# A change to a kernel

A Trainium2 kernel in raw Bass. Each change is traced through the code before it is run; then its result is given, and at the end why.

## The inputs

From the reference program:

~~~python
kernel_name = 'mk_lm_tower_d1_tok_ids512_r4_e4caa2'
~~~

The reference program's inputs, by name, type and shape:

~~~text
x: int32 [8, 256]
L0_tok_pos_table: float32 [512, 128]
L0_tok_nest_table: float32 [16, 128]
L0_tok_seg_table: float32 [8, 128]
L0_tok_W: float32 [384, 128]
L0_attn_W1: float32 [512, 128]
L0_attn_b1: float32 [512]
L0_attn_ln_g: float32 [128]
L0_attn_ln_b: float32 [128]
L0_attn_W2: float32 [128, 128]
L0_attn_b2: float32 [128]
L0_ffn_expert_weights: float32 [1024, 2]
L0_ffn_expert_indices: int32 [1024, 2]
L0_ffn_w1: float32 [8, 128, 512]
L0_ffn_w2: float32 [8, 512, 128]
~~~

## The kernel

This version passes the check below. Parts that the changes do not touch are left out, as marked.

~~~python
import concourse.bass as bass
from concourse import mybir
from contextlib import ExitStack
F32, BF16, I32 = mybir.dt.float32, mybir.dt.bfloat16, mybir.dt.int32
ALU = mybir.AluOpType
ACT = mybir.ActivationFunctionType
P = 128
B, S, D = 8, 256, 128
CH = S // P
NC = B * CH
H, HD = 8, 16
NEST, SEG = 16, 8
PIECES = ((0, 0), (0, 1), (1, 0), (0, 2), (1, 1), (2, 0))
MOVES = tuple(tuple((slot, tuple(side for side in range(2) if pair[side] == piece))
                    for slot, pair in enumerate(PIECES) if piece in pair) for piece in range(3))
NMOVES = sum(len(moves) for moves in MOVES)
KS = HD * len(PIECES)
SC = S + P
HALVES = ((0, 2, 4, 6), (1, 3, 5, 7))
E, FF = 8, 512
FC = FF // P
TM = 1024
MC = TM // P
TOPK = 2
NA = TM * TOPK
NB = (NA + E * (P - 1)) // P
ROW = D + 2
NOBODY = 1 << 20
EPS = 1e-5
PR = 8
RING = 4
LOOPED = NB // RING * RING
AHEAD = 4
R = AHEAD
GR = AHEAD + 2
def build(nc, x, pos_table, nest_table, seg_table, tok_W, W1, b1, ln_g, ln_b, W2, b2, route_w, route_e, w1, w2, out):
    ctx = ExitStack()
    with ctx:
        def sb(name, shape, dt=F32):
            return ctx.enter_context(nc.sbuf_tensor(name, shape, dt))
        def pb(name):
            return ctx.enter_context(nc.psum_tensor(name, [P, 512], F32))
        def sem(name):
            return ctx.enter_context(nc.semaphore(name))
        ident = sb("ident", [P, P])
# ... lines 46 to 60 left out
        PW = sb("PW", [P, CH, D])
# ... lines 62 to 78 left out
        h_all = sb("h_all", [P, NC, D])
        STAT_X, STAT_O, STAT_H = range(3)
        bst = sb("bst", [P, 2, 3, CH, 6])
        mv = sb("mv", [P, 2, 3, CH, 2])
        ve = sb("ve", [P, 2, 3, CH])
        rstd = sb("rstd", [P, 2, 3, CH])
        mhalf = sb("mhalf", [P, 3, CH])
# ... lines 86 to 124 left out
        xb = sb("xb", [P, NB, ROW])
        xbT = sb("xbT", [P, NB * P])
        def scan_row(n, dt=F32):
            v = xbT[0:B, S * n:S * (n + 1)]
            return v if dt == F32 else v.bitcast(dt)
# ... lines 130 to 138 left out
        slots_dram = nc.dram_tensor("slots_dram", (NB * P, ROW), F32, kind="Internal").ap()
        y_dram = nc.dram_tensor("y_dram", (NA, D), F32, kind="Internal").ap()
        bank = [pb(f"bank{i}") for i in range(8)]
        SCORE, PROJ, OUTC, OTB, XB = (0, 1, 2, 3), bank[4], bank[5], bank[6], bank[7]
        names = """ids_in small_in cols_in attnw_in bias_in pos_in rts_in w2_in ident0 ident_ready sel0 sel_ready upper0 upper_ready
        consts rows idx_ready o_cnt c_cnt del dep low nst sgi sgf code_ready tab0 rows_reordered tr_ps tabs_ready w1t_ps w1t_ready pw_ps pw_ready raw0 raw_ready
        pc1 pc2 pc3 pieces_ready code_ps onehot_ready embed_ps h_ready bst_s mv_s ve_s rstd_s xn_ready xt_ps xt_ready
        qk_ps qk_ready gv_ps g_ready v_ready p1_s r1_s p2_s p3_s scores_ps probs_ready masked av_done ot_ready o_ps
        xo_ready xot_ps xa_ready z_ready y_ps h2_ready stored vz
        e_f chosen_s restart_s ranked counted prefix_ps prefix_ready rnd blocks_s slots_ready owner_ready
        xb0 slots_cleared rows_meta xm_ready scattered xbt_ps xbt_ready
        hid_ps hid_ready ye_ps yw_ready ysum_ready out_ready"""
        s = {n: sem(n) for n in names.split()}
        w1_in = [sem(f"w1_in{i}") for i in range(RING)]
        y_out = [sem(f"y_out{i}") for i in range(RING)]
        XB_PARTS = [(n, min(4, NB - n)) for n in range(0, NB, 4)]
        xb_in = [sem(f"xb_in{i}") for i in range(len(XB_PARTS))]
        yb_in = [sem(f"yb_in{i}") for i in range(MC // 2)]
        stk = [sem(f"stacks_in{i}") for i in range(R)]
        def parts(step):
            return [n for n, b, count in ((STAT_X, step + AHEAD, B), (STAT_O, step - 1, B), (STAT_H, step - 3, TM // S)) if 0 <= b < count]
        block = ctx.enter_context(nc.Block())
        @block.sync
        def _(sp):
            sp.dma_start(ids[:, :], x).then_inc(s["ids_in"], 16)
            sp.dma_start(nest_sb[:, :], nest_table).then_inc(s["small_in"], 16)
            sp.dma_start(seg_sb[:, :], seg_table).then_inc(s["small_in"], 16)
# ... lines 166 to 178 left out
            def stack(b):
                q = b % 2
                if b >= R:
                    sp.wait_ge(s["scores_ps"], 4 * (b - R + 1))
                for piece in range(3):
                    sp.wait_ge(s[("p1_s", "p2_s", "p3_s")[piece]], b + 1)
                    for slot, sides in MOVES[piece]:
                        row = stacks[HD * slot:HD * (slot + 1), b % R, :, :, :]
                        if len(sides) == 2:
                            sp.dma_start(row, qkp[piece][:, q, :, :]).then_inc(stk[b % R], 16)
                        else:
                            sp.dma_start(row[:, :, sides[0], :], qkp[piece][:, q, sides[0], :]).then_inc(stk[b % R], 16)
            def store(b):
                sp.wait_ge(s["h2_ready"], b + 1)
                sp.dma_start(out[b].rearrange("(c p) d -> p c d", p=P), h_all[:, CH * b:CH * b + CH, :]).then_inc(s["stored"], 16)
            sp.wait_ge(s["xb0"], 2)
            sp.dma_start(slots_dram.rearrange("(i p) n -> p i n", p=P), xb[:, :, :]).then_inc(s["slots_cleared"], 16)
            for b in range(B):
                stack(b)
# ... lines 198 to 202 left out
            def stage(i, q, first):
                if not first:
                    sp.wait_ge(s["hid_ps"], i - RING + 1)
                e = sp.value_load(owner[0:1, bass.ds(i, 1)], min_val=0, max_val=E - 1)
                sp.dma_start(w1s[q][:, :], w1[bass.ds(e, 1)].rearrange("a p f -> (a p) f")).then_inc(w1_in[q], 16)
# ... lines 208 to 210 left out
            for b in range(TM // S, B - 1):
                store(b)
            sp.wait_ge(s["scattered"], 16 * MC * TOPK)
            for j, (n, m) in enumerate(XB_PARTS):
                sp.dma_start(xb[:, n:n + m, :], slots_dram[P * n:P * (n + m), :].rearrange("(i p) n -> p i n", p=P)).then_inc(xb_in[j], 16)
            store(B - 1)
            with sp.Fori(RING, LOOPED, RING) as i:
# ... lines 218 to 221 left out
            for q in range(RING):
                sp.wait_ge(y_out[q], 16 * len(range(q, NB, RING)))
            for j in range(MC // 2):
                n = 2 * j
                sp.dma_start(yb[:, n:n + 2, :, :], y_dram[TOPK * P * n:TOPK * P * (n + 2), :].rearrange("(c p k) d -> p c k d", p=P, k=TOPK)).then_inc(yb_in[j], 16)
            for n in range(0, MC, 2):
                sp.wait_ge(s["out_ready"], n // 2 + 1)
# ... lines 229 to 231 left out
        def _(pool):
            g = nc.gpsimd
            g.memset(ident[:, :], 0.0).then_inc(s["ident0"], 1)
            g.memset(sel[:, :, :, :], 0.0).then_inc(s["sel0"], 1)
            g.memset(upper[:, :], 1.0).then_inc(s["upper0"], 1)
            pool.wait_ge(s["ident0"], 1)
            g.affine_select(out=ident[:, :], in_=ident[:, :], compare_op=ALU.not_equal, fill=1.0, base=0,
                            pattern=[[-1, P]], channel_multiplier=1).then_inc(s["ident_ready"], 1)
            g.iota(rowi[:, :], pattern=[[0, 1]], base=0, channel_multiplier=1).then_inc(s["rows"], 1)
            pool.wait_ge(s["sel0"], 1)
            v = sel[:, :, :, :].rearrange("k t b (q r) -> k t b q r", r=32)
            for t in range(2):
                for r in range(3):
                    g.memset(v[:, t, :, r, 16 * t:16 * t + (NEST, SEG)[t]], 1.0).then_inc(s["sel0"], 1)
            pool.wait_ge(s["sel0"], 7)
            for t in range(2):
                g.affine_select(out=sel[:, t, :, :], in_=sel[:, t, :, :], compare_op=ALU.is_equal, fill=0.0, base=0,
                                pattern=[[1, B], [0, P]], channel_multiplier=-1).then_inc(s["sel_ready"], 1)
            g.memset(vpad[:, :, :, :, :], 0.0).then_inc(s["vz"], 1)
            pool.wait_ge(s["upper0"], 1)
            g.affine_select(out=upper[:, :], in_=upper[:, :], compare_op=ALU.is_gt, fill=0.0, base=0,
                            pattern=[[1, P]], channel_multiplier=-1).then_inc(s["upper_ready"], 1)
            g.memset(xb[:, :, :], 0.0).then_inc(s["xb0"], 1)
            pool.wait_ge(s["xb0"], 1)
            g.memset(xb[:, :, D:D + 1].bitcast(I32), NOBODY).then_inc(s["xb0"], 1)
            g.iota(block_no[:, :, :], pattern=[[1, NB], [0, E]], base=0, channel_multiplier=0, allow_small_or_imprecise_dtypes=True).then_inc(s["rows"], 1)
            g.iota(xrow[:, :, :, D:D + 1].bitcast(I32), pattern=[[TOPK * P, MC], [1, TOPK], [0, 1]], base=0, channel_multiplier=TOPK).then_inc(s["rows_meta"], 1)
            pool.wait_ge(s["rts_in"], 32)
            g.tensor_copy(xrow[:, :, :, D + 1:D + 2], rw[:, :, :]).then_inc(s["rows_meta"], 1)
            def root(step):
                pool.wait_ge(s["ve_s"], step + AHEAD + 1)
                q, n = step % 2, parts(step)
                lo, hi = n[0], n[-1] + 1
                g.tensor_tensor(rstd[:, q, lo:hi, :], ve[:, q, lo:hi, :], mhalf[:, lo:hi, :], ALU.pow).then_inc(s["rstd_s"], 1)
            def mask(b, n):
                G = 4 * b + n
                pool.wait_ge(s["probs_ready"], G + 1)
                a = probs[:, G % PR, :, 0:2 * P]
                g.affine_select(out=a, in_=a, compare_op=ALU.is_ge, fill=0.0, base=0,
                                pattern=[[0, 2], [0, 2], [1, P]], channel_multiplier=-1).then_inc(s["masked"], 1)
            def gated(b):
                pool.wait_ge(s["xa_ready"], b + 1)
                if b:
                    pool.wait_ge(s["y_ps"], b)
                g.tensor_tensor(z[:, :], xa[:, :], gate[:, b % GR, :], ALU.mult).then_inc(s["z_ready"], 1)
            def scatter(n):
                c, k = n // TOPK, n % TOPK
                pool.wait_ge(s["xm_ready"], c + 1)
                if n == 0:
                    pool.wait_ge(s["slots_ready"], 1)
                    pool.wait_ge(s["slots_cleared"], 16)
                    pool.wait_ge(s["rows_meta"], 2)
                g.indirect_dma_start(slots_dram, bass.IndirectOffsetOnAxis(ap=slot[:, n:n + 1].bitcast(mybir.dt.uint32), axis=0),
                                     xrow[:, c, k, :], None).then_inc(s["scattered"], 16)
            pool.wait_ge(s["consts"], 1)
            for step in range(-AHEAD, 0):
                root(step)
            mask(0, 0)
            sent = 0
            for b in range(B + 2):
                if b < B:
                    mask(b, 1)
                    mask(b, 2)
                if b >= 2:
                    gated(b - 2)
                if b < B:
                    mask(b, 3)
                if parts(b):
                    root(b)
                if b + 1 < B:
                    mask(b + 1, 0)
                while sent < min(2 * TOPK * max(b - 3, 0), MC * TOPK, 3 * max(b - 3, 0)):
                    scatter(sent)
                    sent += 1
            while sent < MC * TOPK:
                scatter(sent)
                sent += 1
            assert sent == MC * TOPK
            def scatter_y(i, q):
                pool.wait_ge(s["yw_ready"], i + 1)
                number = xb[:, i, D:D + 1]
                g.indirect_dma_start(y_dram, bass.IndirectOffsetOnAxis(ap=number.bitcast(mybir.dt.uint32), axis=0),
                                     yw[q][:, :], None, bounds_check=NA - 1, oob_is_err=False).then_inc(y_out[q], 16)
            for i in range(NB):
                scatter_y(i, i % RING)
        @block.scalar
        def _(act):
# ... lines 319 to 335 left out
            a.activation(W1T[:, 1:3, :].rearrange("p k (r h) -> p k r h", h=H),
                         PROJ[:, P:3 * P].rearrange("p (k h r) -> p k r h", k=2, h=H), ACT.Copy).then_inc(s["w1t_ready"], 1)
            a.activation(W2T[:, :], OUTC[:, 0:D], ACT.Copy).then_inc(s["w1t_ready"], 1)
            act.wait_ge(s["tabs_ready"], 1)
            act.wait_ge(s["vz"], 1)
            def evac_x(b):
                act.wait_ge(s["xt_ps"], b + 1)
                if b >= 2:
                    act.wait_ge(s["gv_ps"], b - 1)
                a.activation(xT[:, b % 2, :], XB[:, S:2 * S], ACT.Copy).then_inc(s["xt_ready"], 1)
            def project(b):
                q = b % 2
                act.wait_ge(s["qk_ps"], b + 1)
                if b >= 2:
                    act.wait_ge(s["p3_s"], b - 1)
                for side in range(2):
                    a.activation(qk[:, q, side, :], PROJ[:, side * S:side * S + S], ACT.Silu,
                                 bias=(q_col, k_col)[side]).then_inc(s["qk_ready"], 1)
            def gate_v(b):
                q = b % R
                act.wait_ge(s["gv_ps"], b + 1)
                if b >= R:
                    act.wait_ge(s["av_done"], 2 * (b - R + 1))
                if b >= GR:
                    act.wait_ge(s["z_ready"], b - GR + 1)
                a.activation(gate[:, b % GR, :], PROJ[:, 0:S], ACT.Silu, bias=gate_col).then_inc(s["g_ready"], 1)
                src = PROJ[:, S:2 * S].rearrange("p (c j e r) -> p c j e r", c=CH, e=2, r=HD)
                for e in range(2):
                    a.activation(vpad[:, q, :, e::2, HD * e:HD * e + HD], src[:, :, :, e, :], ACT.Silu).then_inc(s["v_ready"], 1)
            def silu(b, n):
                G = 4 * b + n
                act.wait_ge(s["scores_ps"], G + 1)
                if G >= PR:
                    act.wait_ge(s["av_done"], (G - PR) // 2 + 1)
                i = 2 * (G % 2)
                for k in range(2):
                    last = a.activation(probs[:, G % PR, k, :], bank[SCORE[i + k]][:, 0:SC], ACT.Silu, scale=HD ** -0.5)
                last.then_inc(s["probs_ready"], 1)
            def evac_o(b):
                act.wait_ge(s["av_done"], 2 * b + 2)
                if b:
                    act.wait_ge(s["o_ps"], b)
                a.activation(oT[:, :], OTB[:, 0:S], ACT.Copy).then_inc(s["ot_ready"], 1)
            def affine(b):
                act.wait_ge(s["xot_ps"], b + 1)
                if b:
                    act.wait_ge(s["z_ready"], b)
                a.activation(xa[:, :], OUTC[:, S:2 * S], ACT.Identity, scale=g_col, bias=b_col).then_inc(s["xa_ready"], 1)
            for b in range(AHEAD - 1):
                evac_x(b)
                project(b)
                if b == AHEAD - 2:
                    silu(0, 0)
                gate_v(b)
            for b in range(B + 2):
                if b < B:
                    silu(b, 1)
                if b + 3 < B:
                    evac_x(b + 3)
                if 1 <= b <= B:
                    evac_o(b - 1)
# ... lines 397 to 406 left out
                if b + 3 < B:
                    gate_v(b + 3)
            def gelu(i, q, first):
                act.wait_ge(s["hid_ps"], i + 1)
                if not first:
                    act.wait_ge(s["ye_ps"], i - RING + 1)
                a.activation(hid[q][:, :], bank[q][:, :], ACT.Gelu).then_inc(s["hid_ready"], 1)
            for i in range(RING):
                gelu(i, i, True)
            with act.Fori(RING, LOOPED, RING) as i:
                for q in range(RING):
                    gelu(i + q, q, False)
            for i in range(LOOPED, NB):
                gelu(i, i % RING, False)
        @block.vector
        def _(dve):
            v = nc.vector
            v.memset(mhalf[:, :, :], -0.5).then_inc(s["consts"], 1)
            v.memset(tabT[:, :, :], 0.0).then_inc(s["tab0"], 1)
            v.memset(raw[:, 1:3, :], 0.0).then_inc(s["raw0"], 1)
# ... lines 427 to 430 left out
            opens, closes = (40, 91, 123), (41, 93, 125)
            v.tensor_scalar(cmpf[:, 6, :], ids[:, :], 39990.0, None, ALU.is_gt).then_inc(s["sgf"], 1)
            for n in range(3):
                for sign, codes, done in ((0, opens, "o_cnt"), (3, closes, "c_cnt")):
                    if n == 0:
                        v.tensor_scalar(cmpf[:, sign, :], ids[:, :], float(codes[0]), None, ALU.is_equal).then_inc(s[done], 1)
                    else:
                        dve.wait_ge(s[done], n)
                        v.scalar_tensor_tensor(cmpf[:, sign + n, :], ids[:, :], float(codes[n]), cmpf[:, sign + n - 1, :],
                                               ALU.is_equal, ALU.add).then_inc(s[done], 1)
                if n == 0:
                    dve.wait_ge(s["consts"], 2)
                    dve.wait_ge(s["sgf"], 1)
                    v.tensor_tensor_scan(segf[:, :], cmpf[:, 6, :], zeroB[:, :], 0.0, ALU.add, ALU.add).then_inc(s["sgi"], 1)
            dve.wait_ge(s["o_cnt"], 3)
            dve.wait_ge(s["c_cnt"], 3)
# ... lines 447 to 449 left out
            dve.wait_ge(s["del"], 1)
            v.tensor_tensor_scan(depth[:, :], delta[:, :], zeroB[:, :], 0.0, ALU.add, ALU.add).then_inc(s["dep"], 1)
            dve.wait_ge(s["sgi"], 2)
            v.tensor_scalar(segi8[:, :], segi[:, :], 7, None, ALU.bitwise_and).then_inc(s["sgi"], 1)
            dve.wait_ge(s["dep"], 1)
            v.tensor_tensor_scan(lowest[:, :], depth[:, :], zeroB[:, :], 0.0, ALU.min, ALU.min).then_inc(s["low"], 1)
            dve.wait_ge(s["low"], 1)
            v.tensor_tensor(nestf[:, :], depth[:, :], lowest[:, :], ALU.subtract).then_inc(s["nst"], 1)
            dve.wait_ge(s["nst"], 1)
            v.tensor_scalar(code[:, 0, :], nestf[:, :], 0.0, float(NEST - 1), ALU.max, ALU.min).then_inc(s["code_ready"], 1)
            dve.wait_ge(s["sgi"], 3)
            v.tensor_copy(code[:, 1, :], segi8[:, :]).then_inc(s["code_ready"], 1)
            dve.wait_ge(s["rows"], 1)
            v.tensor_scalar(row32[:, :], rowi[:, :], 31, None, ALU.bitwise_and).then_inc(s["idx_ready"], 1)
            dve.wait_ge(s["idx_ready"], 1)
            v.tensor_copy(rowf[:, :], row32[:, :]).then_inc(s["idx_ready"], 1)
            dve.wait_ge(s["idx_ready"], 2)
            v.tensor_scalar(rowge[:, :], rowf[:, :], 16.0, -16.0, ALU.is_ge, ALU.mult).then_inc(s["idx_ready"], 1)
            dve.wait_ge(s["idx_ready"], 3)
            v.tensor_tensor(rowcode[:, :], rowf[:, :], rowge[:, :], ALU.add).then_inc(s["idx_ready"], 1)
            dve.wait_ge(s["raw_ready"], 1)
            dve.wait_ge(s["bias_in"], 96)
            v.tensor_copy(rhs_pieces[:, :, :], raw[:, :, :]).then_inc(s["pc1"], 1)
            dve.wait_ge(s["pc1"], 1)
            v.tensor_tensor(rest[:, :, :], raw[:, :, :], rhs_pieces[:, :, :], ALU.subtract).then_inc(s["pc2"], 1)
            dve.wait_ge(s["pc2"], 1)
            v.tensor_copy(rhs_pieces[32:64, :, :], rest[32:64, :, :])
            v.tensor_copy(piece2[64:96, :, :], rest[64:96, :, :]).then_inc(s["pc3"], 1)
            dve.wait_ge(s["pc3"], 1)
            v.tensor_tensor(rhs_pieces[64:96, :, :], rest[64:96, :, :], piece2[64:96, :, :], ALU.subtract)
            v.memset(rhs_pieces[96:128, :, :], 0.0).then_inc(s["pieces_ready"], 1)
            dve.wait_ge(s["idx_ready"], 4)
            def spread(n):
                dve.wait_ge(s["code_ps"], n + 1)
                v.tensor_scalar(onehot[:, 2 * n:2 * n + 2, :], bank[SCORE[n]][:, :].rearrange("p (b s) -> p b s", b=2),
                                rowcode[:, 0:1], None, ALU.is_equal).then_inc(s["onehot_ready"], 1)
            spread(0)
            dve.wait_ge(s["pw_ready"], 1)
            def embed(b):
                q = b % 2
                hb = h_all[:, CH * b:CH * b + CH, :]
                dve.wait_ge(s["embed_ps"], b + 1)
                v.tensor_tensor(hb, XB[:, 0:S].rearrange("p (c n) -> p c n", c=CH), PW[:, :, :], ALU.add).then_inc(s["h_ready"], 1)
            made = 0
            def statistics(step):
                nonlocal made
                q, n = step % 2, parts(step)
                if STAT_X in n:
                    dve.wait_ge(s["h_ready"], step + AHEAD + 1)
                if STAT_H in n:
                    dve.wait_ge(s["h2_ready"], step - 2)
                for part in reversed(n):
                    if part == STAT_O:
                        dve.wait_ge(s["o_ps"], step)
                    for c in range(CH):
                        src = OUTC[:, P * c:P * c + P] if part == STAT_O else h_all[:, CH * (step + AHEAD if part == STAT_X else step - 3) + c, :]
                        v.bn_stats(bst[:, q, part, c, :], src).then_inc(s["bst_s"], 1)
                for part in reversed(n):
                    for c in range(CH):
                        made += 1
                        dve.wait_ge(s["bst_s"], made)
                        v.bn_aggr(mv[:, q, part, c, :], bst[:, q, part, c, :]).then_inc(s["mv_s"], 1)
                dve.wait_ge(s["mv_s"], made)
                v.tensor_scalar(ve[:, q, n[0]:n[-1] + 1, :], mv[:, q, n[0]:n[-1] + 1, :, 1], EPS, None, ALU.add).then_inc(s["ve_s"], 1)
            def normalise(b):
                q, p = b % 2, (b - AHEAD) % 2
                dve.wait_ge(s["rstd_s"], b + 1)
                if b >= 2:
                    dve.wait_ge(s["xt_ps"], b - 1)
                for c in range(CH):
                    v.tensor_scalar(xn[:, q, c, :], h_all[:, CH * b + c, :], mv[:, p, STAT_X, c, 0:1], rstd[:, p, STAT_X, c:c + 1],
                                    ALU.subtract, ALU.mult).then_inc(s["xn_ready"], 1)
            def split_first(b):
                q = b % 2
                dve.wait_ge(s["qk_ready"], 2 * (b + 1))
                if b >= 2:
                    dve.wait_ge(stk[(b - 2) % R], 16 * NMOVES * ((b - 2) // R + 1))
                v.tensor_copy(qkp[0][:, q, :, :], qk[:, q, :, :]).then_inc(s["p1_s"], 1)
            def split_rest(b):
                q = b % 2
                dve.wait_ge(s["p1_s"], b + 1)
                v.tensor_tensor(qkr[:, q, :, :], qk[:, q, :, :], qkp[0][:, q, :, :], ALU.subtract).then_inc(s["r1_s"], 1)
                if b >= AHEAD:
                    normalise2(b - AHEAD, 0)
                dve.wait_ge(s["r1_s"], b + 1)
                v.tensor_copy(qkp[1][:, q, :, :], qkr[:, q, :, :]).then_inc(s["p2_s"], 1)
                if b >= AHEAD:
                    normalise2(b - AHEAD, 1)
                dve.wait_ge(s["p2_s"], b + 1)
                v.tensor_tensor(qkp[2][:, q, :, :], qkr[:, q, :, :], qkp[1][:, q, :, :], ALU.subtract).then_inc(s["p3_s"], 1)
            def normalise2(b, c):
                p = (b + 1) % 2
                dve.wait_ge(s["rstd_s"], b + 2 + AHEAD)
                if b:
                    dve.wait_ge(s["xot_ps"], b)
                v.tensor_scalar(xo[:, c, :], OUTC[:, P * c:P * c + P], mv[:, p, STAT_O, c, 0:1], rstd[:, p, STAT_O, c:c + 1],
                                ALU.subtract, ALU.mult).then_inc(s["xo_ready"], 1)
            def residual(b):
                hb = h_all[:, CH * b:CH * b + CH, :]
                dve.wait_ge(s["y_ps"], b + 1)
                v.tensor_tensor(hb, XB[:, S:2 * S].rearrange("p (c n) -> p c n", c=CH), hb, ALU.add).then_inc(s["h2_ready"], 1)
            def normalise3(b):
                p = (b + 3) % 2
                dve.wait_ge(s["rstd_s"], b + 4 + AHEAD)
                for c in range(CH):
                    n = CH * b + c
                    v.tensor_scalar(xrow[:, n, :, 0:D], h_all[:, n, :].unsqueeze(1).to_broadcast([P, TOPK, D]),
                                    mv[:, p, STAT_H, c, 0:1], rstd[:, p, STAT_H, c:c + 1], ALU.subtract, ALU.mult).then_inc(s["xm_ready"], 1)
            def route():
                NJ = MC * TOPK
                dve.wait_ge(s["rts_in"], 32)
                v.tensor_copy(re_f[:, :], re_i[:, :, :].rearrange("p c k -> p (c k)")).then_inc(s["e_f"], 1)
                v.memset(restart[:, :, :], 1.0).then_inc(s["restart_s"], 1)
                dve.wait_ge(s["e_f"], 1)
                for e in range(E):
                    last = v.tensor_scalar(chosen[:, e, :], re_f[:, :], float(e), None, ALU.is_equal)
                last.then_inc(s["chosen_s"], 1)
                dve.wait_ge(s["restart_s"], 1)
                v.memset(restart[:, :, 0:1], 0.0).then_inc(s["restart_s"], 1)
                dve.wait_ge(s["restart_s"], 2)
                dve.wait_ge(s["chosen_s"], 1)
                v.tensor_tensor_scan(rank[:, :, :].rearrange("p e j -> p (e j)"), restart[:, :, :].rearrange("p e j -> p (e j)"),
                                     chosen[:, :, :].rearrange("p e j -> p (e j)"), 0.0, ALU.mult, ALU.add).then_inc(s["ranked"], 1)
                dve.wait_ge(s["ranked"], 1)
                v.tensor_copy(count_bf[:, :], rank[:, :, NJ - 1]).then_inc(s["counted"], 1)
                dve.wait_ge(s["prefix_ps"], 1)
                v.tensor_copy(prefix[:, :, :], OTB[:, 0:2 * E].rearrange("p (a e) -> p a e", a=2)).then_inc(s["prefix_ready"], 1)
                dve.wait_ge(s["prefix_ready"], 1)
                steps = 0
                def then(ins):
                    nonlocal steps
                    steps += 1
                    ins.then_inc(s["rnd"], 1)
                    dve.wait_ge(s["rnd"], steps)
                then(v.tensor_scalar(full_i[:, :], prefix[:, 1, :], float(P - 1), None, ALU.add))
                then(v.tensor_scalar(blocks_i[:, :], full_i[:, :], P.bit_length() - 1, None, ALU.arith_shift_right))
                then(v.tensor_copy(blocks[:, :], blocks_i[:, :]))
                then(v.tensor_tensor_scan(ends[:, :], blocks[:, :], zeros8[:, :], 0.0, ALU.add, ALU.add))
                then(v.tensor_tensor(starts[:, :], ends[:, :], blocks[:, :], ALU.subtract))
                then(v.scalar_tensor_tensor(offset[:, :], starts[:, :], float(P), prefix[:, 0, :], ALU.mult, ALU.add))
                then(v.tensor_tensor(place[:, :, :], rank[:, :, :], offset[:, :].unsqueeze(2).to_broadcast([P, E, NJ]), ALU.add))
                then(v.tensor_tensor(placed[:, :, :], place[:, :, :], chosen[:, :, :], ALU.mult))
                then(v.tensor_reduce(slot_f[:, :], placed[:, :, :].rearrange("p e j -> p j e"), mybir.AxisListType.X, ALU.add))
                v.tensor_scalar(slot[:, :], slot_f[:, :], -1.0, None, ALU.add).then_inc(s["slots_ready"], 1)
                dve.wait_ge(s["rows"], 2)
                then(v.tensor_tensor(passed[:, :, :], block_no[:, :, :], ends[:, :].unsqueeze(1).to_broadcast([P, NB, E]), ALU.is_ge))
                then(v.tensor_reduce(owner_f[:, :], passed[:, :, :], mybir.AxisListType.X, ALU.add))
                v.tensor_scalar(owner[:, :], owner_f[:, :], float(E - 1), None, ALU.min).then_inc(s["owner_ready"], 1)
            embed(0)
            statistics(-AHEAD)
            for n in range(1, B // 2):
                spread(n)
            normalise(0)
            for b in range(AHEAD - 1):
                embed(b + 1)
                statistics(b + 1 - AHEAD)
                split_first(b)
                normalise(b + 1)
                split_rest(b)
            route()
            for b in range(B + 2):
                if b + 4 < B:
                    embed(b + 4)
                if parts(b):
                    statistics(b)
                if b + 3 < B:
                    split_first(b + 3)
                if b + 4 < B:
                    normalise(b + 4)
                if b >= 2:
                    residual(b - 2)
                if b + 3 < B:
                    split_rest(b + 3)
                elif b <= B:
                    for c in range(CH):
                        normalise2(b - 1, c)
                if 3 <= b < 3 + TM // S:
                    normalise3(b - 3)
            for j, (n, m) in enumerate(XB_PARTS):
                dve.wait_ge(s["xbt_ps"], j + 1)
                v.tensor_copy(xbT[:, P * n:P * (n + m)], bank[4 + j % 2][:, 0:P * m]).then_inc(s["xbt_ready"], 1)
            def weigh(i, q, first):
                dve.wait_ge(s["ye_ps"], i + 1)
                if not first:
                    dve.wait_ge(y_out[q], (i - q) * (16 // RING))
                v.tensor_scalar(yw[q][:, :], bank[6 + q % 2][:, 0:D], xb[:, bass.ds(i, 1), D + 1], None, ALU.mult).then_inc(s["yw_ready"], 1)
            for i in range(RING):
                weigh(i, i, True)
# ... lines 638 to 642 left out
            for n in range(0, MC, 2):
                dve.wait_ge(yb_in[n // 2], 16)
                v.tensor_tensor(ysum[:, n:n + 2, :], yb[:, n:n + 2, 0, :], yb[:, n:n + 2, 1, :], ALU.add).then_inc(s["ysum_ready"], 1)
                if n:
                    dve.wait_ge(s["ysum_ready"], n // 2)
                    v.tensor_tensor(ysum[:, n - 2:n, :], ysum[:, n - 2:n, :], h_all[:, n - 2:n, :], ALU.add).then_inc(s["out_ready"], 1)
            dve.wait_ge(s["ysum_ready"], MC // 2)
            v.tensor_tensor(ysum[:, MC - 2:MC, :], ysum[:, MC - 2:MC, :], h_all[:, MC - 2:MC, :], ALU.add).then_inc(s["out_ready"], 1)
        @block.tensor
        def _(pe):
# ... lines 653 to 669 left out
            mm(XB[:, 256:256 + D], tabT[:, 0, :], tokW_sb[:, 1, :], start=True, stop=False)
            mm(XB[:, 256:256 + D], tabT[:, 1, :], tokW_sb[:, 2, :], start=False, stop=True).then_inc(s["pw_ps"], 1)
            pe.wait_ge(s["attnw_in"], 32)
            for k in range(4):
                tr(PROJ[:, P * k:P * k + P], W1_sb[:, k, :], ident[:, :])
            tr(OUTC[:, 0:D], W2_sb[:, :], ident[:, :]).then_inc(s["w1t_ps"], 1)
            pe.wait_ge(s["code_ready"], 2)
            pe.wait_ge(s["sel_ready"], 2)
            for n in range(B // 2):
                for b in (2 * n, 2 * n + 1):
                    dst = bank[SCORE[n]][:, S * (b % 2):S * (b % 2) + S]
                    mm(dst, sel[:, 0, b, :], code[:, 0, :], start=True, stop=False)
                    last = mm(dst, sel[:, 1, b, :], code[:, 1, :], start=False, stop=True)
                last.then_inc(s["code_ps"], 1)
            def embed(b):
                pe.wait_ge(s["onehot_ready"], b // 2 + 1)
                if b == 0:
                    pe.wait_ge(s["pieces_ready"], 1)
                if b >= 1:
                    pe.wait_ge(s["xt_ready"], b)
                    pe.wait_ge(s["h_ready"], b)
                for c in range(CH):
                    last = mm(XB[:, P * c:P * c + P], onehot[:, b, P * c:P * c + P], rhs_pieces[:, 0, :], start=True, stop=True)
                last.then_inc(s["embed_ps"], 1)
            def transpose_x(b):
                pe.wait_ge(s["xn_ready"], CH * (b + 1))
                if b >= AHEAD + 2:
                    pe.wait_ge(s["h2_ready"], b - AHEAD - 1)
                pe.wait_ge(s["h_ready"], b + 1)
                for c in range(CH):
                    last = tr(XB[:, S + P * c:S + P * c + P], xn[:, b % 2, c, :], ident[:, :])
                last.then_inc(s["xt_ps"], 1)
            def project_qk(b):
                pe.wait_ge(s["xt_ready"], b + 1)
                if b == 0:
                    pe.wait_ge(s["w1t_ready"], 4)
                if b:
                    pe.wait_ge(s["v_ready"], 2 * b)
                for side in range(2):
                    last = mm(PROJ[:, side * S:side * S + S], W1T[:, 1 + side, :], xT[:, b % 2, :], start=True, stop=True)
                last.then_inc(s["qk_ps"], 1)
            def project_gv(b):
                pe.wait_ge(s["qk_ready"], 2 * (b + 1))
                mm(PROJ[:, 0:S], W1T[:, 0, :], xT[:, b % 2, :], start=True, stop=True)
                for c in range(CH):
                    dst = PROJ[:, S + P * c:S + P * c + P]
                    mm(dst, xT[:, b % 2, P * c:P * c + P], W1T[:, 3, :], start=True, stop=False)
                    last = mm(dst, ones_bf[:, :], rhs_pieces[:, 1, :], start=False, stop=True)
                last.then_inc(s["gv_ps"], 1)
            def scores(b, n):
                G, q = 4 * b + n, b % R
                if n == 0:
                    pe.wait_ge(stk[q], 16 * NMOVES * (b // R + 1))
                if G >= 2:
                    pe.wait_ge(s["probs_ready"], G - 1)
                i = 2 * (G % 2)
                for k, h in enumerate(HALVES[n // 2][2 * (n % 2):2 * (n % 2) + 2]):
                    dst, kk, qq = bank[SCORE[i + k]], stacks[:, q, h, 1, :], stacks[:, q, h, 0, :]
                    mm(dst[:, P:SC], kk[:, 0:P], qq, start=True, stop=True)
                    last = mm(dst[:, 0:P], kk[:, P:S], qq[:, P:S], start=True, stop=True)
                last.then_inc(s["scores_ps"], 1)
            def attend(b, half):
                q = b % R
                pe.wait_ge(s["masked"], 4 * b + 2 * half + 2)
                if half == 0:
                    pe.wait_ge(s["v_ready"], 2 * (b + 1))
                    if b == 0:
                        pe.wait_ge(s["prefix_ready"], 1)
                    else:
                        pe.wait_ge(s["ot_ready"], b)
                for c in range(CH):
                    for j, h in enumerate(HALVES[half]):
                        pr = probs[:, (4 * b + 2 * half + j // 2) % PR, j % 2, :]
                        dst = OTB[32 * j:32 * j + 32, P * c:S]
                        last = mm(dst, vpad[:, q, c, h, :], pr[:, P:SC] if c == 0 else pr[:, 0:P],
                                  start=(half == 0 and c == 0), stop=(half == 1 and c == 1), skip_group_check=True)
                last.then_inc(s["av_done"], 1)
            def transpose_o(b):
                pe.wait_ge(s["ot_ready"], b + 1)
                if b:
                    pe.wait_ge(s["xa_ready"], b)
                for c in range(CH):
                    last = tr(OUTC[:, P * c:P * c + P], oT[:, P * c:P * c + P], ident[:, :])
                last.then_inc(s["o_ps"], 1)
            def transpose_xo(b):
                pe.wait_ge(s["xo_ready"], CH * (b + 1))
                for c in range(CH):
                    last = tr(OUTC[:, S + P * c:S + P * c + P], xo[:, c, :], ident[:, :])
                last.then_inc(s["xot_ps"], 1)
            def out_proj(b):
                pe.wait_ge(s["z_ready"], b + 1)
                pe.wait_ge(s["h_ready"], min(b + 3 + AHEAD, B))
                if b:
                    pe.wait_ge(s["h2_ready"], b)
                for c in range(CH):
                    dst = XB[:, S + P * c:S + P * c + P]
                    mm(dst, z[:, P * c:P * c + P], W2T[:, :], start=True, stop=False)
                    last = mm(dst, ones_bf[:, :], rhs_pieces[:, 2, :], start=False, stop=True)
                last.then_inc(s["y_ps"], 1)
# ... lines 769 to 775 left out
                    scores(0, 0)
                project_gv(b)
            pe.wait_ge(s["upper_ready"], 1)
            pe.wait_ge(s["counted"], 1)
            mm(OTB[:, 0:E], upper[:, :], count_bf[:, :], start=True, stop=True)
            mm(OTB[:, E:2 * E], ones_bf[:, :], count_bf[:, :], start=True, stop=True).then_inc(s["prefix_ps"], 1)
            for b in range(B + 2):
                if b < B:
                    scores(b, 1)
                if 1 <= b <= B:
                    attend(b - 1, 1)
                if b + 3 < B:
                    transpose_x(b + 3)
                if b < B:
                    scores(b, 2)
                if b >= 2:
                    transpose_xo(b - 2)
                if b + 3 < B:
                    project_qk(b + 3)
                if b < B:
                    scores(b, 3)
                if 1 <= b <= B:
                    transpose_o(b - 1)
                if b + 4 < B:
                    embed(b + 4)
                if b + 1 < B:
                    scores(b + 1, 0)
                if b + 3 < B:
                    project_gv(b + 3)
                if b >= 2:
                    out_proj(b - 2)
                if b < B:
                    attend(b, 0)
            def transpose_slots(j):
                n, m = XB_PARTS[j]
                pe.wait_ge(xb_in[j], 16)
                if j >= 2:
                    pe.wait_ge(s["xbt_ready"], j - 1)
                else:
                    pe.wait_ge(s["h2_ready"], B)
                for i in range(m):
                    last = tr(bank[4 + j % 2][:, P * i:P * i + P], xb[:, n + i, 0:D], ident[:, :])
                last.then_inc(s["xbt_ps"], 1)
            def up(i, q, first):
                pe.wait_ge(w1_in[q], 16 * (i // RING + 1) if isinstance(i, int) else (i + RING - q) * (16 // RING))
                if not first:
                    pe.wait_ge(s["hid_ready"], i - RING + 1)
                for f in range(FC):
                    last = mm(bank[q][:, P * f:P * f + P], w1s[q][:, P * f:P * f + P], xbT[:, bass.ds(i * P, P)], start=True, stop=True)
                last.then_inc(s["hid_ps"], 1)
            def down(i, q, first):
                pe.wait_ge(s["hid_ready"], i + 1)
                if not first:
                    pe.wait_ge(s["yw_ready"], i - 1)
                e = pe.value_load(owner[0:1, bass.ds(i, 1)], min_val=0, max_val=E - 1)
                for f in range(FC):
                    last = mm(bank[6 + q % 2][:, 0:D], hid[q][:, P * f:P * f + P], w2_sb[:, bass.ds(e * (FC * D) + f * D, D)],
                              start=(f == 0), stop=(f == FC - 1))
                last.then_inc(s["ye_ps"], 1)
            for j in range(2):
                transpose_slots(j)
            pe.wait_ge(s["owner_ready"], 1)
            pe.wait_ge(s["w2_in"], 16 * (B // 2))
            for i in range(2):
                pe.wait_ge(s["xbt_ready"], 1)
                up(i, i, True)
            for i in range(2, RING):
                transpose_slots(i)
                up(i, i, True)
                down(i - 2, i - 2, i < 4)
            for j in range(RING, len(XB_PARTS)):
                transpose_slots(j)
            pe.wait_ge(s["xbt_ready"], len(XB_PARTS))
            with pe.Fori(RING, LOOPED, RING) as i:
                for q in range(RING):
                    up(i + q, q, False)
# ... lines 852 to 857 left out
_INS = ["x", "L0_tok_pos_table", "L0_tok_nest_table", "L0_tok_seg_table", "L0_tok_W", "L0_attn_W1", "L0_attn_b1",
        "L0_attn_ln_g", "L0_attn_ln_b", "L0_attn_W2", "L0_attn_b2", "L0_ffn_expert_weights", "L0_ffn_expert_indices",
        "L0_ffn_w1", "L0_ffn_w2"]
def kernel(**inputs):
# ... lines 862 to 867 left out
    for name in _INS:
        a = np.ascontiguousarray(inputs[name])
        arrays[f"in_{name}"] = a
        args.append(nc.dram_tensor(f"in_{name}", a.shape, mybir.dt.from_np(a.dtype), kind="ExternalInput").ap())
    out = nc.dram_tensor("out", (8, 256, 128), mybir.dt.float32, kind="ExternalOutput").ap()
# ... lines 873 to 876 left out
~~~

## The check

Each version is built for the chip and then run in the instruction-level simulator with its race detector on. The run must end, and the outputs must be finite and agree with the reference within bounds. A version can fail by a data race, a semaphore race, a deadlock, NaN or inf, wrong values, a read of memory that it has not written, or a refusal by the build. The simulator fills memory that was never written with NaN and refuses most reads of bytes that still belong to an earlier tile.

## Change 1, to the kernel above

~~~diff
--- before.py
+++ after.py
@@ -142,7 +142,7 @@
         SCORE, PROJ, OUTC, OTB, XB = (0, 1, 2, 3), bank[4], bank[5], bank[6], bank[7]
         names = """ids_in small_in cols_in attnw_in bias_in pos_in rts_in w2_in ident0 ident_ready sel0 sel_ready upper0 upper_ready
         consts rows idx_ready o_cnt c_cnt del dep low nst sgi sgf code_ready tab0 rows_reordered tr_ps tabs_ready w1t_ps w1t_ready pw_ps pw_ready raw0 raw_ready
-        pc1 pc2 pc3 pieces_ready code_ps onehot_ready embed_ps h_ready bst_s mv_s ve_s rstd_s xn_ready xt_ps xt_ready
+        pc1 pc2 pc3 pieces_ready code_ps onehot_ready embed_ps h_ready bstx_s mvx_s vex_s rstdx_s bst_s mv_s ve_s rstd_s xn_ready xt_ps xt_ready
         qk_ps qk_ready gv_ps g_ready v_ready p1_s r1_s p2_s p3_s scores_ps probs_ready masked av_done ot_ready o_ps
         xo_ready xot_ps xa_ready z_ready y_ps h2_ready stored vz
         e_f chosen_s restart_s ranked counted prefix_ps prefix_ready rnd blocks_s slots_ready owner_ready
@@ -152,11 +152,12 @@
         w1_in = [sem(f"w1_in{i}") for i in range(RING)]
         y_out = [sem(f"y_out{i}") for i in range(RING)]
         XB_PARTS = [(n, min(4, NB - n)) for n in range(0, NB, 4)]
+        SLOT_BANKS = (4, 2) + tuple(4 + j % 2 for j in range(2, len(XB_PARTS)))
         xb_in = [sem(f"xb_in{i}") for i in range(len(XB_PARTS))]
         yb_in = [sem(f"yb_in{i}") for i in range(MC // 2)]
         stk = [sem(f"stacks_in{i}") for i in range(R)]
-        def parts(step):
-            return [n for n, b, count in ((STAT_X, step + AHEAD, B), (STAT_O, step - 1, B), (STAT_H, step - 3, TM // S)) if 0 <= b < count]
+        def later_parts(step):
+            return [n for n, b, count in ((STAT_O, step - 1, B), (STAT_H, step - 3, TM // S)) if 0 <= b < count]
         block = ctx.enter_context(nc.Block())
         @block.sync
         def _(sp):
@@ -258,9 +259,12 @@
             g.iota(xrow[:, :, :, D:D + 1].bitcast(I32), pattern=[[TOPK * P, MC], [1, TOPK], [0, 1]], base=0, channel_multiplier=TOPK).then_inc(s["rows_meta"], 1)
             pool.wait_ge(s["rts_in"], 32)
             g.tensor_copy(xrow[:, :, :, D + 1:D + 2], rw[:, :, :]).then_inc(s["rows_meta"], 1)
+            def root_x(b):
+                pool.wait_ge(s["vex_s"], b + 1)
+                g.tensor_tensor(rstd[:, b % 2, STAT_X, :], ve[:, b % 2, STAT_X, :], mhalf[:, STAT_X, :], ALU.pow).then_inc(s["rstdx_s"], 1)
             def root(step):
-                pool.wait_ge(s["ve_s"], step + AHEAD + 1)
-                q, n = step % 2, parts(step)
+                pool.wait_ge(s["ve_s"], step)
+                q, n = step % 2, later_parts(step)
                 lo, hi = n[0], n[-1] + 1
                 g.tensor_tensor(rstd[:, q, lo:hi, :], ve[:, q, lo:hi, :], mhalf[:, lo:hi, :], ALU.pow).then_inc(s["rstd_s"], 1)
             def mask(b, n):
@@ -284,28 +288,28 @@
                 g.indirect_dma_start(slots_dram, bass.IndirectOffsetOnAxis(ap=slot[:, n:n + 1].bitcast(mybir.dt.uint32), axis=0),
                                      xrow[:, c, k, :], None).then_inc(s["scattered"], 16)
             pool.wait_ge(s["consts"], 1)
-            for step in range(-AHEAD, 0):
-                root(step)
+            for b in range(AHEAD):
+                root_x(b)
             mask(0, 0)
             sent = 0
             for b in range(B + 2):
                 if b < B:
                     mask(b, 1)
                     mask(b, 2)
+                if b + AHEAD < B:
+                    root_x(b + AHEAD)
                 if b >= 2:
                     gated(b - 2)
+                if 1 <= b <= B:
+                    root(b)
                 if b < B:
                     mask(b, 3)
-                if parts(b):
-                    root(b)
                 if b + 1 < B:
                     mask(b + 1, 0)
-                while sent < min(2 * TOPK * max(b - 3, 0), MC * TOPK, 3 * max(b - 3, 0)):
+                upto = {4: 2, 5: 4, 6: 7, 7: 10}.get(b, MC * TOPK if b >= B else 0)
+                while sent < upto:
                     scatter(sent)
                     sent += 1
-            while sent < MC * TOPK:
-                scatter(sent)
-                sent += 1
             assert sent == MC * TOPK
             def scatter_y(i, q):
                 pool.wait_ge(s["yw_ready"], i + 1)
@@ -387,7 +391,7 @@
                 if b == AHEAD - 2:
                     silu(0, 0)
                 gate_v(b)
-            for b in range(B + 2):
+            for b in range(B + 1):
                 if b < B:
                     silu(b, 1)
                 if b + 3 < B:
@@ -411,7 +415,9 @@
                 if not first:
                     act.wait_ge(s["ye_ps"], i - RING + 1)
                 a.activation(hid[q][:, :], bank[q][:, :], ACT.Gelu).then_inc(s["hid_ready"], 1)
-            for i in range(RING):
+            gelu(0, 0, True)
+            affine(B - 1)
+            for i in range(1, RING):
                 gelu(i, i, True)
             with act.Fori(RING, LOOPED, RING) as i:
                 for q in range(RING):
@@ -490,19 +496,26 @@
                 hb = h_all[:, CH * b:CH * b + CH, :]
                 dve.wait_ge(s["embed_ps"], b + 1)
                 v.tensor_tensor(hb, XB[:, 0:S].rearrange("p (c n) -> p c n", c=CH), PW[:, :, :], ALU.add).then_inc(s["h_ready"], 1)
+            def statistics_x(b):
+                dve.wait_ge(s["h_ready"], b + 1)
+                for c in range(CH):
+                    v.bn_stats(bst[:, b % 2, STAT_X, c, :], h_all[:, CH * b + c, :]).then_inc(s["bstx_s"], 1)
+                for c in range(CH):
+                    dve.wait_ge(s["bstx_s"], CH * b + c + 1)
+                    v.bn_aggr(mv[:, b % 2, STAT_X, c, :], bst[:, b % 2, STAT_X, c, :]).then_inc(s["mvx_s"], 1)
+                dve.wait_ge(s["mvx_s"], CH * (b + 1))
+                v.tensor_scalar(ve[:, b % 2, STAT_X, :], mv[:, b % 2, STAT_X, :, 1], EPS, None, ALU.add).then_inc(s["vex_s"], 1)
             made = 0
             def statistics(step):
                 nonlocal made
-                q, n = step % 2, parts(step)
-                if STAT_X in n:
-                    dve.wait_ge(s["h_ready"], step + AHEAD + 1)
+                q, n = step % 2, later_parts(step)
                 if STAT_H in n:
                     dve.wait_ge(s["h2_ready"], step - 2)
                 for part in reversed(n):
                     if part == STAT_O:
                         dve.wait_ge(s["o_ps"], step)
                     for c in range(CH):
-                        src = OUTC[:, P * c:P * c + P] if part == STAT_O else h_all[:, CH * (step + AHEAD if part == STAT_X else step - 3) + c, :]
+                        src = OUTC[:, P * c:P * c + P] if part == STAT_O else h_all[:, CH * (step - 3) + c, :]
                         v.bn_stats(bst[:, q, part, c, :], src).then_inc(s["bst_s"], 1)
                 for part in reversed(n):
                     for c in range(CH):
@@ -512,8 +525,8 @@
                 dve.wait_ge(s["mv_s"], made)
                 v.tensor_scalar(ve[:, q, n[0]:n[-1] + 1, :], mv[:, q, n[0]:n[-1] + 1, :, 1], EPS, None, ALU.add).then_inc(s["ve_s"], 1)
             def normalise(b):
-                q, p = b % 2, (b - AHEAD) % 2
-                dve.wait_ge(s["rstd_s"], b + 1)
+                q = p = b % 2
+                dve.wait_ge(s["rstdx_s"], b + 1)
                 if b >= 2:
                     dve.wait_ge(s["xt_ps"], b - 1)
                 for c in range(CH):
@@ -539,7 +552,7 @@
                 v.tensor_tensor(qkp[2][:, q, :, :], qkr[:, q, :, :], qkp[1][:, q, :, :], ALU.subtract).then_inc(s["p3_s"], 1)
             def normalise2(b, c):
                 p = (b + 1) % 2
-                dve.wait_ge(s["rstd_s"], b + 2 + AHEAD)
+                dve.wait_ge(s["rstd_s"], b + 1)
                 if b:
                     dve.wait_ge(s["xot_ps"], b)
                 v.tensor_scalar(xo[:, c, :], OUTC[:, P * c:P * c + P], mv[:, p, STAT_O, c, 0:1], rstd[:, p, STAT_O, c:c + 1],
@@ -550,7 +563,7 @@
                 v.tensor_tensor(hb, XB[:, S:2 * S].rearrange("p (c n) -> p c n", c=CH), hb, ALU.add).then_inc(s["h2_ready"], 1)
             def normalise3(b):
                 p = (b + 3) % 2
-                dve.wait_ge(s["rstd_s"], b + 4 + AHEAD)
+                dve.wait_ge(s["rstd_s"], b + 3)
                 for c in range(CH):
                     n = CH * b + c
                     v.tensor_scalar(xrow[:, n, :, 0:D], h_all[:, n, :].unsqueeze(1).to_broadcast([P, TOPK, D]),
@@ -596,26 +609,27 @@
                 then(v.tensor_reduce(owner_f[:, :], passed[:, :, :], mybir.AxisListType.X, ALU.add))
                 v.tensor_scalar(owner[:, :], owner_f[:, :], float(E - 1), None, ALU.min).then_inc(s["owner_ready"], 1)
             embed(0)
-            statistics(-AHEAD)
+            statistics_x(0)
             for n in range(1, B // 2):
                 spread(n)
             normalise(0)
             for b in range(AHEAD - 1):
                 embed(b + 1)
-                statistics(b + 1 - AHEAD)
+                statistics_x(b + 1)
                 split_first(b)
                 normalise(b + 1)
                 split_rest(b)
             route()
-            for b in range(B + 2):
+            for b in range(B + 1):
                 if b + 4 < B:
                     embed(b + 4)
-                if parts(b):
+                    statistics_x(b + 4)
+                if b >= 1:
                     statistics(b)
+                if b + 4 < B:
+                    normalise(b + 4)
                 if b + 3 < B:
                     split_first(b + 3)
-                if b + 4 < B:
-                    normalise(b + 4)
                 if b >= 2:
                     residual(b - 2)
                 if b + 3 < B:
@@ -627,7 +641,9 @@
                     normalise3(b - 3)
             for j, (n, m) in enumerate(XB_PARTS):
                 dve.wait_ge(s["xbt_ps"], j + 1)
-                v.tensor_copy(xbT[:, P * n:P * (n + m)], bank[4 + j % 2][:, 0:P * m]).then_inc(s["xbt_ready"], 1)
+                v.tensor_copy(xbT[:, P * n:P * (n + m)], bank[SLOT_BANKS[j]][:, 0:P * m]).then_inc(s["xbt_ready"], 1)
+                if j == 1:
+                    residual(B - 1)
             def weigh(i, q, first):
                 dve.wait_ge(s["ye_ps"], i + 1)
                 if not first:
@@ -779,25 +795,25 @@
             pe.wait_ge(s["counted"], 1)
             mm(OTB[:, 0:E], upper[:, :], count_bf[:, :], start=True, stop=True)
             mm(OTB[:, E:2 * E], ones_bf[:, :], count_bf[:, :], start=True, stop=True).then_inc(s["prefix_ps"], 1)
-            for b in range(B + 2):
+            for b in range(B + 1):
                 if b < B:
                     scores(b, 1)
-                if 1 <= b <= B:
+                if b >= 1:
                     attend(b - 1, 1)
                 if b + 3 < B:
                     transpose_x(b + 3)
                 if b < B:
                     scores(b, 2)
+                if b + 4 < B:
+                    embed(b + 4)
                 if b >= 2:
                     transpose_xo(b - 2)
                 if b + 3 < B:
                     project_qk(b + 3)
                 if b < B:
                     scores(b, 3)
-                if 1 <= b <= B:
+                if b >= 1:
                     transpose_o(b - 1)
-                if b + 4 < B:
-                    embed(b + 4)
                 if b + 1 < B:
                     scores(b + 1, 0)
                 if b + 3 < B:
@@ -811,10 +827,12 @@
                 pe.wait_ge(xb_in[j], 16)
                 if j >= 2:
                     pe.wait_ge(s["xbt_ready"], j - 1)
-                else:
-                    pe.wait_ge(s["h2_ready"], B)
+                if j == 1:
+                    pe.wait_ge(s["probs_ready"], 4 * B)
+                if j == 3:
+                    pe.wait_ge(s["xa_ready"], B)
                 for i in range(m):
-                    last = tr(bank[4 + j % 2][:, P * i:P * i + P], xb[:, n + i, 0:D], ident[:, :])
+                    last = tr(bank[SLOT_BANKS[j]][:, P * i:P * i + P], xb[:, n + i, 0:D], ident[:, :])
                 last.then_inc(s["xbt_ps"], 1)
             def up(i, q, first):
                 pe.wait_ge(w1_in[q], 16 * (i // RING + 1) if isinstance(i, int) else (i + RING - q) * (16 // RING))
@@ -832,13 +850,16 @@
                     last = mm(bank[6 + q % 2][:, 0:D], hid[q][:, P * f:P * f + P], w2_sb[:, bass.ds(e * (FC * D) + f * D, D)],
                               start=(f == 0), stop=(f == FC - 1))
                 last.then_inc(s["ye_ps"], 1)
-            for j in range(2):
-                transpose_slots(j)
+            transpose_slots(0)
+            transpose_slots(1)
+            pe.wait_ge(s["xbt_ready"], 1)
+            up(0, 0, True)
+            transpose_xo(B - 1)
+            up(1, 1, True)
+            out_proj(B - 1)
             pe.wait_ge(s["owner_ready"], 1)
             pe.wait_ge(s["w2_in"], 16 * (B // 2))
-            for i in range(2):
-                pe.wait_ge(s["xbt_ready"], 1)
-                up(i, i, True)
+            pe.wait_ge(s["xbt_ready"], 2)
             for i in range(2, RING):
                 transpose_slots(i)
                 up(i, i, True)
~~~

### Trace

1. The hunks in order.
 - Names: adds semaphores `bstx_s mvx_s vex_s rstdx_s`.
 - `SLOT_BANKS`: NB = 3064 // 128 = 23, so `XB_PARTS` has 6 entries and the tuple is (4, 2, 4, 5, 4, 5). `parts` becomes `later_parts`.
 - Pool: `root_x`, a renumbered `root`, new placement, new scatter quotas.
 - ACT: main loop to B+1; `gelu(0)`, `affine(7)`, then gelu 1..3.
 - DVE: `statistics_x`, new wait values, loop to B+1, `residual(7)` after slot copy 1.
 - PE: loop to B+1, `embed` earlier, slot waits changed (`h2_ready` B removed; `probs_ready` 32 and `xa_ready` 8 added), and a tail with `up(0)`, `transpose_xo(7)`, `up(1)`, `out_proj(7)`.

2. X statistics. `statistics_x(b)` gives 2 `bstx_s`, 2 `mvx_s` and 1 `vex_s`. For b=0 the waits are 1, 2, then `mvx_s` 2; for b=7 they are 15, 16, then 16. `root_x(b)` waits `vex_s` b+1 and `normalise(b)` waits `rstdx_s` b+1. Does `ve[:, b % 2, STAT_X]` get overwritten under Pool? `statistics_x(2)` comes after `normalise(0)`, which waited `rstdx_s` 1, so `root_x(0)` has read it. The write to `rstd` by `root_x(6)` waits `vex_s` 7, issued on DVE after `normalise(4)`. Each slot is two deep and ordered.

3. Later statistics. `statistics(b)` runs for b=1..8, so `ve_s` after step b is b; `root(b)` waits `ve_s` b. `later_parts` is [O] for 1, 2, 7, 8 and [O, H] for 3..6, a contiguous range. `normalise2(b-1)` waits `rstd_s` b, and `normalise3(b-3)` waits `rstd_s` b. At b=8, `normalise2(7)` waits 8 and the eighth root exists. `made` counts only these parts, matching `bst_s` and `mv_s`. The counts agree.

4. Loop order, middle trip b=3. DVE `embed(7)` waits `embed_ps` 8; PE `embed(7)` follows `transpose_x(6)` and waits `xt_ready` 7, given by `evac_x(6)` on ACT in the same trip. `transpose_x(6)` waits `h2_ready` 1, from DVE trip 2. DVE `normalise(7)` needs `root_x(7)`, behind `mask(3,2)`, which needs scores and silu of that group. PE reaches `scores(3,2)` without DVE trip 3. Part of the ACT loop is left out, so its internal order is not judged; the printed part shows no cycle.

5. Scatter quotas. At b=4 rows n=0,1 need `xm_ready` 1, after `normalise3(0)` in DVE trip 3. At b=6, n=6 needs c=3, `xm_ready` 4, from DVE trip 4. At b=7, n=9 needs `xm_ready` 5, from trip 5. At b=8 all 16 are sent, before `gated(7)` at b=9. The assert sees 16.

6. Is there a deadlock in the tail? `gelu(0)` needs `up(0)`, which needs `xbt_ready` 1 and so slot DMA 0. SP issues every xb part before `store(B - 1)`, after stores 4..6 that need `h2_ready` 7. `residual(6)` is in DVE trip 8. Then `up(0)`, `gelu(0)`, PE `transpose_xo(7)` (`xo_ready` 16, from `normalise2(7)`), `affine(7)`, `gated(7)`, `out_proj(7)` and `residual(7)` follow in a line. DVE takes slot copy 1 first, whose transpose PE has already issued. No cycle appears.

7. Banks of the early slots.
 - Bank 4: the last PROJ reader is `gate_v(7)`; `attend(7, 0)` waited `v_ready` 16.
 - Bank 2: `probs_ready` 32 covers G=31, which also frees banks 0, 1 and 3.
 - `up(2)` into bank 2 follows the new wait `xbt_ready` 2.
 - Bank 5: slot 3 waits `xa_ready` 8, and DVE's reads were over before `transpose_xo(7)`.
 - Slots 4 and 5 wait `xbt_ready` 3 and 4, freeing banks 4 and 5.

8. Banks 6 and 7 for `down`. `down(0)` writes bank 6, OTB; `transpose_o(7)` waited `ot_ready` 8, so that is free. `down(1)` writes `bank[6 + q % 2][:, 0:D]` with q=1, that is bank 7, XB. The last XB reader is `residual(7)`, `XB[:, S:2 * S]` on DVE, after `y_ps` 8. Which PE wait follows that read? The old line was `pe.wait_ge(s["h2_ready"], B)` in slots 0 and 1, now gone.

9. PE waits between `out_proj(7)` and `down(1)`: `owner_ready` 1 and `w2_in` 64, both independent of the residual; `xbt_ready` 2; slot 2 with `xb_in[2]` and `xbt_ready` 1; `up(2)` with `w1_in[2]`; `down(0)` with `hid_ready` 1; slot 3 with `xb_in[3]`, `xbt_ready` 2, `xa_ready` 8; `up(3)` with `w1_in[3]`; `down(1)` with `hid_ready` 2. DVE gives `xbt_ready` 2 on the copy just before `residual(7)`, and 3 only after it. `hid_ready` 2 follows `affine(7)`, upstream of the residual. `down(1)` is called with first = True (3 < 4), so `yw_ready` is not waited for. The `w1_in` loads of the first ring are waited at 16, and the printed SP order puts later stages behind `store(7)`. `out_proj(7)` itself waits only `h2_ready` 7.

10. Do the two accesses collide? Columns 256..511 are read and columns 0..127 written, so no bytes overlap, but it is one bank across all four quadrants. The Trainium skill's PSUM page says a TensorE write and a VectorE read in one bank and quadrant collide even at disjoint columns, and asks for a semaphore guard by bank. The kernel does this elsewhere: `out_proj` waits `h_ready` before writing the right half of XB while embed reads the left half.

11. Remaining places. `hid`, `w1s` and `yw` have declarations left out, so aliasing with `z`, `xa` or `gate` cannot be judged. `xbT` columns 0..511 are written before `up(0)` and `up(1)`. Later, `down(3)` writes bank 7 behind `yw_ready` 2, so after the residual.

12. Weighing: counts, slots and the tail's progress hold. One pair is left unordered: `residual(7)` reading bank 7 on DVE and `down(1)` writing bank 7 on PE, once guarded by `h2_ready` 8. Timing may keep them apart, since several PE steps lie between, but no semaphore does. The forecast is a reported race on that PSUM bank; the doubt is whether the detector counts disjoint columns by order alone.

Verdict before the run: it fails with a data race (chance of passing: 24 in 100).

### Result

The version failed with a data race.

~~~text
PsumBankConflict: PSUM bank conflict (core 0): PE WRITE(bank7) and the earlier DVE READ(bank7) both use PSUM bank 7, partitions 0-31, and nothing orders them: the earlier instruction is DVE instruction #249 and engine PE is only synchronized with DVE instructions through #248.
Prior Instruction I-1535 : DVE TensorTensor wait:S[y_ps]>=8 out=[dt.float32@h_all_set+1792:[[2048, 128], [1, 256]]] in=[dt.float32@bank7_set+256:[[512, 128], [1, 256]], dt.float32@h_all_set+1792:[[2048, 128], [1, 256]]] op=AluOpType.add  update:S[h2_ready]++1
Current Instruction I-2376 :  PE Matmult out=[dt.float32@bank7_set:[[512, 128], [1, 128]]] in=[dt.float32@w2_sb_set:R[PE_tmp_2374][[4096, 128], [1, 128]], dt.float32@hid1_set:[[512, 128], [1, 128]]] start_tensor_calc=True stop_tensor_calc=False tile_size=(128, 128) tile_position=(0, 0) 
~~~

## Trying a fix

Steps 8 and 9 found it: DVE #249 is `residual(7)` reading bank 7 after `y_ps` 8, and the PE Matmult into bank 7 is `down(1)`. PE is synchronized only through #248, slot copy 1. It must wait for `h2_ready` 8 before that write.

~~~diff
--- before.py
+++ after.py
@@ -864,4 +864,6 @@
                 transpose_slots(i)
                 up(i, i, True)
+                if i == 3:
+                    pe.wait_ge(s["h2_ready"], B)
                 down(i - 2, i - 2, i < 4)
             for j in range(RING, len(XB_PARTS)):
~~~

`h2_ready` 8 comes from `residual(7)` itself, so the first write of `down(1)` follows its read. The wait closes no cycle: DVE needs only slot copy 1 and `y_ps` 8, and PE has issued `transpose_slots(1)` and `out_proj(7)` earlier. Banks 4, 5, 6 and 2 keep their guards. The remaining risk is a second fault hidden by this one, in the left-out declarations or the left-out tail. Chance of passing: 88 in 100.

The patched version passed the check.

The run confirms that one wait before `down(1)` removes the conflict and that no further fault shows in the simulator; the patched version was not run on a chip. The patch cures the fault. It gives up only the overlap of `residual(7)` with `down(1)` and the PE work queued behind it; slots 0 to 3, `up(0)` to `up(3)` and `down(0)` stay ahead of the wait.

## Why change 1 failed

The deciding rule is in the Trainium skill's PSUM page: a VectorE read and a TensorE write in one bank and quadrant need a semaphore between them, even at disjoint columns. Before the change `pe.wait_ge(s["h2_ready"], B)` in slots 0 and 1 stood ahead of every `down`, so it covered this pair.

A chip would be exposed too: by the skill page, such accesses overlapping in time raise `PSUM_COLLISION` and can return wrong data. Whether they would overlap here was not run; several PE steps lie between.

The trace in hindsight. The forecast before the first run was right. Steps 8 and 9 decided it: they named the pair on bank 7 and listed the PE waits between. Step 9 has one false phrase, "`out_proj(7)` itself waits only `h2_ready` 7": it also waits `z_ready` 8 and `h_ready` 8, neither of which follows the residual. The message settles step 12's doubt: disjoint columns are reported by bank. The pass of the patched version, with one added wait, bears out for the simulator the progress and count findings of steps 2 to 7, and no second fault showed. Step 4 left the ACT order open because lines are missing, and step 11 left aliasing open for the same reason.

To carry over. When a last stage is moved past a point where one wait covered a whole PSUM bank, list every later access to that bank by another engine in the same quadrants, reads and other columns included. Before the first on each such engine, find a wait that can pass only after the stage's last access has completed. It may be a wait on that access itself or on work that is ordered after it, as `yw_ready` 2 is for `residual(7)`.
